# A change to a kernel

A Trainium2 kernel in Tile. Each change is traced through the code before it is run; then its result is given, and at the end why.

## The inputs

The reference program's inputs, by name, type and shape:

~~~text
L0_attn_x: float32 [16, 256, 128]
L0_attn_W_qkv: float32 [128, 384]
L0_attn_ln_gamma: float32 [8]
L0_attn_ln_beta: float32 [8]
L0_attn_W_proj: float32 [128, 128]
L0_attn_b_proj: float32 [128]
L0_ffn_Wqkv: float32 [6, 128, 3072]
L0_ffn_q_scale: float32 [6, 64]
L0_ffn_k_scale: float32 [6, 64]
L0_ffn_Wo: float32 [6, 1024, 128]
L0_ffn_ln_g: float32 [6, 128]
L0_ffn_ln_b: float32 [6, 128]
L0_ffn_W1: float32 [6, 128, 682]
L0_ffn_b1: float32 [6, 682]
L0_ffn_W2: float32 [6, 341, 128]
L0_ffn_b2: float32 [6, 128]
~~~

## The kernel

This version passes the check below.

~~~python
from contextlib import ExitStack
import numpy as np
import concourse.bass as bass
import concourse.tile as tile
from concourse import mybir
from concourse.masks import make_identity
from concourse._compat import with_exitstack
F32 = mybir.dt.float32
FR = mybir.dt.float32r
HP = mybir.dt.float16
BF = mybir.dt.bfloat16
AF = mybir.ActivationFunctionType
ALU = mybir.AluOpType
AX = mybir.AxisListType
PSUM = bass.MemoryType.PSUM
DEPTH = 6
LAYERS = 6
WB = 2
NV = 4
NSUM = 8
LAG_S, LAG_P, LAG_V, LAG_W = 1, 2, 3, 4
OFF_S, OFF_V, OFF_W, OFF_F = 1.1, 0.16, 0.9, 0.0
LOAD_AT = 9
LASTG = 1
TAIL = True
SPLIT = (2, 3, 2, 1)
SPLIT0 = (2, 2, 2, 1, 1)
USE = dict(p=0, t=1, v=1, s=2, w=3, f=3)
LQ0, LH0, LS0, LO0, LN0 = 2, 4, 6, 7, 9
F0 = (0.3, 0.3, 0.6, 0.4, 0.6, 0.3)
NB = 16
NG = 4
GB = 4
H = 16
EPS = 1e-5
CHUNKS = ((0, 128), (128, 128), (256, 85))
QPRE = 2.0
KPRE = 4.0
MASK = 1e30
VPRE = 16.0
WOPRE = 64.0
WPRE = 64.0
@with_exitstack
def kernel_body(
    ctx: ExitStack,
    tc: tile.TileContext,
    x_in,
    w0,
    g0,
    be0,
    wp0,
    bp0,
    wqkv,
    qsc,
    ksc,
    wo,
    lng,
    lnb,
    w1,
    b1,
    w2,
    b2,
    tabs,
    masks,
    out,
):
    nc = tc.nc
    V, S, G, T = nc.vector, nc.scalar, nc.gpsimd, nc.tensor
    dma = nc.sync.dma_start
    const = ctx.enter_context(tc.tile_pool(name="const", bufs=1))
    dpool = ctx.enter_context(tc.tile_pool(name="dram", bufs=1, space=bass.MemoryType.DRAM))
    ident = const.tile([128, 128], F32, name="ident")
    make_identity(nc, ident)
    onesm = const.tile([128, 128], F32, name="onesm")
    G.memset(onesm, 1.0 / 128.0)
    center = const.tile([128, 128], F32, name="center")
    V.tensor_tensor(center, ident, onesm, ALU.subtract)
    epst = const.tile([128, 1], F32, name="epst")
    G.memset(epst, EPS)
    tiny = const.tile([128, 1], F32, name="tiny")
    G.memset(tiny, 1e-36)
    xg = [const.tile([128, GB, 257], F32, name=f"xg{g}") for g in range(NG)]
    for g in range(NG):
        G.memset(xg[g][64:128, :, 0:1], 0.0)
    r1d = [dpool.tile([128, 8, 128], F32, name=f"r1d{g}") for g in range(NG)]
    wpool = ctx.enter_context(tc.tile_pool(name="wpool", bufs=1))
    w2t = wpool.tile([128, 3, 128], F32, name="w2t")
    G.memset(w2t, 0.0)
    b1t = wpool.tile([128, 2, 3], F32, name="b1t")
    G.memset(b1t, 0.0)
    w1hl = wpool.tile([128, 2, 2, 384], FR, name="w1hl")
    wohl = wpool.tile([128, 2, 8, 128], HP, name="wohl")
    b2t = wpool.tile([128, 1], F32, name="b2t")
    wq = [wpool.tile([128, 2, 512], HP, name=f"wqkv{n}") for n in range(6)]
    tqs = {}
    def load_qkv(i, n):
        raw = wpool.tile([128, 512], F32, name="wraw", bufs=2)
        dma(raw, wqkv[i][:, n * 512 : n * 512 + 512])
        S.activation(wq[n][:, 0], raw, AF.Copy, scale=WPRE)
        V.scalar_tensor_tensor(wq[n][:, 1], raw, WPRE, wq[n][:, 0], ALU.mult, ALU.subtract)
    def load_tq(i):
        tq = wpool.tile([128, 2, 2, 2, 2, 32], F32, name="tq", bufs=2)
        raw = wpool.tile([128, 512], F32, name="wraw", bufs=2)
        tab = raw.rearrange("p (s j f g d) -> p s j f g d", s=2, j=2, f=2, g=2)
        dma(tab, tabs)
        raw = wpool.tile([128, 512], F32, name="wraw", bufs=2)
        for s, src in ((0, qsc), (1, ksc)):
            rep = raw[:, s * 64 : s * 64 + 64]
            dma(rep, src[i].partition_broadcast(128))
            for pt in range(2):
                V.tensor_tensor(
                    tq[:, s, pt],
                    tab[:, s, pt],
                    rep.rearrange("p (f o d) -> p f o d", f=2, o=1).to_broadcast([128, 2, 2, 32]),
                    ALU.mult,
                )
        tqs[i] = tq
    def load_wo(i):
        for hb in range(2):
            rawf = wpool.tile([128, 4, 128], F32, name="wraw", bufs=2)
            dma(rawf, wo[i][:, hb * 4 : hb * 4 + 4])
            S.activation(wohl[:, 0, hb * 4 : hb * 4 + 4], rawf, AF.Copy, scale=WOPRE)
            V.scalar_tensor_tensor(
                wohl[:, 1, hb * 4 : hb * 4 + 4], rawf, WOPRE, wohl[:, 0, hb * 4 : hb * 4 + 4], ALU.mult, ALU.subtract
            )
    def column(dst, src):
        dma(dst, src.rearrange("(f o) -> f o", o=1))
    def load_w1(i, bank):
        gb = wpool.tile([128, 2], F32, name="gb", bufs=1)
        column(gb[:, 0:1], lng[i])
        column(gb[:, 1:2], lnb[i])
        for t in range(2):
            raw = wpool.tile([128, 512], F32, name="wraw", bufs=2)
            G.memset(raw[:, 341:384], 0.0)
            dma(raw[:, 0:341], w1[i][:, t * 341 : t * 341 + 341])
            for n, (a, k) in enumerate(CHUNKS):
                column(b1t[0:k, t, n : n + 1], b1[i][t * 341 + a : t * 341 + a + k])
            pm = bank()
            for n in range(3):
                T.matmul(
                    pm[:, n : n + 1], raw[:, n * 128 : n * 128 + 128], gb[:, 1:2], start=(n == 0), stop=(n == 2)
                )
            V.tensor_tensor(b1t[:, t], b1t[:, t], pm[:, 0:3], ALU.add)
            V.tensor_scalar(raw[:, 0:384], raw[:, 0:384], gb[:, 0:1], None, ALU.mult)
            pm = bank()
            T.matmul(pm[:, 0:384], center, raw[:, 0:384], start=True, stop=True)
            S.copy(raw[:, 0:384], pm[:, 0:384])
            V.tensor_copy(w1hl[:, 0, t], raw[:, 0:384])
            G.tensor_tensor(w1hl[:, 1, t], raw[:, 0:384], w1hl[:, 0, t].bitcast(F32), ALU.subtract)
    def load_w2(i):
        for n, (a, k) in enumerate(CHUNKS):
            dma(w2t[0:k, n], w2[i][a : a + k])
        column(b2t, b2[i])
    S.preload_act_table_set("natural_log_exp_and_others")
    def merge(parts):
        todo = []
        for off, n, gen in parts:
            for c in range(n):
                todo.append(((c + off) / n, len(todo), gen))
        for _, _, gen in sorted(todo, key=lambda e: e[:2]):
            next(gen, None)
    def first_attention(p1, p2, p3, pqp, psp0, pop, pyp, ptp=None):
        ptp = ptp or pyp
        def rsqrt(dst, src, scale):
            if dst.shape[1] != 128:
                S.activation(dst, src, AF.Ln, bias=epst, scale=scale)
                S.activation(dst, dst, AF.Exp, scale=-0.5)
                return
            n = dst.shape[1]
            a = p3.tile([128, n], F32, name=f"rqa{n}")
            b = p3.tile([128, n], F32, name=f"rqb{n}")
            V.tensor_scalar(b, src, scale, EPS, ALU.mult, ALU.add)
            S.activation(a, b, AF.Ln)
            S.activation(a, a, AF.Exp, scale=-0.5)
            V.tensor_tensor(b, b, a, ALU.mult)
            V.tensor_tensor(b, b, a, ALU.mult)
            V.tensor_scalar(b, b, -0.5, 1.5, ALU.mult, ALU.add)
            V.tensor_tensor(dst, b, a, ALU.mult)
        def row_stats(xt, pre):
            mu = p3.tile([128, 4], F32, name=f"{pre}mu")
            rs = p3.tile([128, 4], F32, name=f"{pre}rs")
            sq = p3.tile([128, 128], F32, name="sq0")
            for t in range(4):
                S.activation(sq, xt[:, t], AF.Copy, scale=-1.0 / 128.0, accum_out=mu[:, t : t + 1])
            for t in range(4):
                S.activation(sq, xt[:, t], AF.Square, bias=mu[:, t : t + 1], accum_out=rs[:, t : t + 1])
            rsqrt(rs, rs, 1.0 / 128.0)
            return mu, rs
        U = {}
        class Unit:
            pass
        def load_x(u):
            e = U[u] = Unit()
            e.xt = p3.tile([128, 4, 128], F32, name="xt", bufs=5)
            dma(e.xt, x_in[2 * u : 2 * u + 2].rearrange("b (j t) c -> t (b j) c", j=2))
        w0r = p1.tile([128, 384], F32, name="w0r", bufs=1)
        load_x(0)
        dma(w0r, w0)
        wp = p3.tile([128, 2, 128], F32, name="wp", bufs=1)
        for c in range(2):
            dma(wp[c * 64 : c * 64 + 64], wp0)
        gam = p1.tile([128, 8], F32, name="gam", bufs=1)
        bet = p1.tile([128, 8], F32, name="bet", bufs=1)
        bpt = p3.tile([128, 128], F32, name="bpt", bufs=1)
        dma(gam, g0.partition_broadcast(128))
        dma(bet, be0.partition_broadcast(128))
        dma(bpt, bp0.partition_broadcast(128))
        pm = pqp.tile([128, 512], F32, name="pq")
        T.matmul(pm[:, 0:384], onesm, w0r, start=True, stop=True)
        V.tensor_tensor(w0r, w0r, pm[:, 0:384], ALU.subtract)
        w3 = w0r[:, 0:256].rearrange("p (h d) -> p h d", d=8)
        wm = p1.tile([128, 32], F32, name="wm", bufs=1)
        V.tensor_reduce(wm, w3, AX.X, ALU.add)
        V.tensor_scalar(wm, wm, 0.125, None, ALU.mult)
        V.tensor_tensor(w3, w3, wm.unsqueeze(2).to_broadcast([128, 32, 8]), ALU.subtract)
        w0hl = p1.tile([128, 2, 384], FR, name="w0hl", bufs=1)
        V.tensor_copy(w0hl[:, 0], w0r)
        V.tensor_tensor(w0hl[:, 1], w0r, w0hl[:, 0].bitcast(F32), ALU.subtract)
        NV0 = 12
        v0 = [p3.tile([128, 2, 8, 18], HP, name=f"v0_{t}", bufs=1) for t in range(NV0)]
        for t in range(NV0):
            G.memset(v0[t][:, 0, :, 16:18], 1.0)
            G.memset(v0[t][:, 1, :, 16:18], 0.0)
        def stage_load(u):
            if u:
                load_x(u)
            e = U[u]
            _, e.rs = row_stats(e.xt, "a")
            e.rv = p1.tile([128, 4], F32, name="rv")
            V.tensor_scalar(e.rv, e.rs, VPRE, None, ALU.mult)
            yield
            e.xnt = p1.tile([128, 2, 4, 128], FR, name="xnt")
            pt = ptp.tile([128, 4, 128], F32, name="pt" if ptp is not pyp else "py")
            for t in range(4):
                T.transpose(pt[:, t], e.xt[:, t], ident)
            S.copy(e.xnt[:, 0], pt)
            V.tensor_tensor(e.xnt[:, 1], pt, e.xnt[:, 0].bitcast(F32), ALU.subtract)
            G.tensor_tensor(e.xt, e.xt, bpt.unsqueeze(1).to_broadcast([128, 4, 128]), ALU.add)
            yield
        def stage_qkv(u):
            e = U[u]
            e.qk = p1.tile([128, 4, 256], F32, name="qk")
            for t in range(4):
                pq = pqp.tile([128, 512], F32, name="pq")
                for n, (a, b) in enumerate(((0, 0), (0, 1), (1, 0))):
                    T.matmul(pq[:, 0:384], e.xnt[:, a, t], w0hl[:, b], start=(n == 0), stop=(n == 2))
                S.activation(e.qk[:, t], pq[:, 0:256], AF.Copy, scale=e.rs[:, t : t + 1])
                v = v0[(4 * u + t) % NV0]
                pv = pq[:, 256:384].rearrange("p (m e) -> p m e", m=8)
                rv = e.rv[:, t : t + 1]
                S.activation(v[:, 0, :, 0:16], pv, AF.Copy, scale=rv)
                V.scalar_tensor_tensor(v[:, 1, :, 0:16], pv, rv, v[:, 0, :, 0:16], ALU.mult, ALU.subtract)
                yield
            qk3 = e.qk.rearrange("p t (h d) -> p (t h) d", d=8)
            sq = p1.tile([128, 128, 8], F32, name="sqk")
            S.activation(sq, qk3, AF.Square)
            sm = p1.tile([128, 128], F32, name="sm")
            V.tensor_reduce(sm, sq, AX.X, ALU.add)
            rsqrt(sm, sm, 0.125)
            V.tensor_tensor(qk3, qk3, sm.unsqueeze(2).to_broadcast([128, 128, 8]), ALU.mult)
            G.tensor_tensor(qk3, qk3, gam.unsqueeze(1).to_broadcast([128, 128, 8]), ALU.mult)
            G.tensor_tensor(qk3, qk3, bet.unsqueeze(1).to_broadcast([128, 128, 8]), ALU.add)
            yield
        def stage_heads(u):
            e = U[u]
            e.hl = []
            for s in range(2):
                src = e.qk[:, :, s * 128 : s * 128 + 128].rearrange("p t (h d) -> p t h d", d=8)
                hl = p1.tile([128, 4, 16, 4, 8], HP, name=f"hl{s}")
                for t in range(4):
                    hi, lo = hl[:, t, :, 0], hl[:, t, :, 2 if s else 1]
                    S.copy(hi, src[:, t])
                    G.tensor_tensor(lo, src[:, t], hi, ALU.subtract)
                    if s:
                        V.tensor_copy(hl[:, t, :, 1:4:2], hl[:, t, :, 0:3:2])
                    else:
                        V.tensor_copy(hl[:, t, :, 2:4], hl[:, t, :, 0:2])
                tr = p2.tile([128, 4, 4, 128], HP, name=f"tr{s}")
                nc.sync.dma_start_transpose(
                    tr.rearrange("p t i q -> p (t i) q"), hl.rearrange("p t h a d -> p (t h a d)")
                )
                e.hl.append(tr)
                yield
        def stage_soft(u, n2):
            e = U[u]
            p0 = p2.tile([128, 2, 8, 128], F32, name="p0")
            for n in range(2):
                t = 2 * n2 + n
                for jj in range(2):
                    ps = psp0.tile([128, 4, 2, 64], F32, name="ps")
                    for i in range(4):
                        for c in range(2):
                            cols = slice(64 * c, 64 * c + 64)
                            for vp in range(2):
                                r = slice(64 * jj + 32 * vp, 64 * jj + 32 * vp + 32)
                                T.matmul(
                                    ps[64 * vp : 64 * vp + 64, i, c],
                                    e.hl[0][r, t, i, cols],
                                    e.hl[1][r, t, i, cols],
                                    start=True,
                                    stop=True,
                                )
                    nm = p2.tile([128, 8], F32, name="nm0", bufs=4)
                    psf = ps.rearrange("p i c k -> p (i c) k")
                    V.tensor_reduce(nm, psf, AX.X, ALU.max)
                    V.tensor_tensor(
                        p0[:, n, 4 * jj : 4 * jj + 4].rearrange("p i (c k) -> p (i c) k", c=2),
                        psf,
                        nm.unsqueeze(2).to_broadcast([128, 8, 64]),
                        ALU.subtract,
                    )
                    yield
            e.pt = {}
            for n in range(2):
                pf = p0[:, n]
                S.activation(pf, pf, AF.Exp)
                ph = p2.tile([128, 2, 8, 128], HP, name="ph")
                S.copy(ph[:, 0], pf)
                G.tensor_tensor(ph[:, 1], pf, ph[:, 0], ALU.subtract)
                e.pt[n] = p3.tile([128, 16, 128], HP, name="pt0", bufs=3)
                nc.sync.dma_start_transpose(e.pt[n], ph.rearrange("p l m k -> p (l m k)"))
                yield
        def stage_out(u, n2):
            e = U[u]
            for n in range(2):
                t = 2 * n2 + n
                pt0 = e.pt[n]
                v = v0[(4 * u + t) % NV0]
                o0 = p3.tile([128, 2, 8, 8], F32, name="o0")
                for c in range(2):
                    r = slice(64 * c, 64 * c + 64)
                    po = pop.tile([128, 8, 18], F32, name="po")
                    for gm in range(8):
                        p = gm % 4 * 2 + gm // 4
                        for q, (a, b) in enumerate(((0, 0), (0, 1), (1, 0))):
                            T.matmul(po[:, p], pt0[r, a * 8 + gm], v[r, b, p], start=(q == 0), stop=(q == 2))
                    rc = p3.tile([128, 8], F32, name="rc0")
                    V.reciprocal(rc, po[:, :, 16])
                    for hp in range(2):
                        h = slice(64 * hp, 64 * hp + 64)
                        V.tensor_tensor(
                            o0[h, c],
                            po[h, :, hp * 8 : hp * 8 + 8],
                            rc[h].unsqueeze(2).to_broadcast([64, 8, 8]),
                            ALU.mult,
                        )
                yield
                py = pyp.tile([128, 512], F32, name="py")
                T.transpose(py[:, 0:128], o0.rearrange("p c a b -> p (c a b)"), ident)
                ot0 = p3.tile([128, 128], F32, name="ot0")
                S.copy(ot0, py[:, 0:128])
                py = pyp.tile([128, 512], F32, name="py")
                for c in range(2):
                    r = slice(64 * c, 64 * c + 64)
                    for hp in range(2):
                        T.matmul(
                            py[r, 0:128],
                            ot0[r, hp * 64 : hp * 64 + 64],
                            wp[r, hp],
                            start=(hp == 0),
                            stop=(hp == 1),
                        )
                V.scalar_tensor_tensor(e.xt[:, t], py[:, 0:128], 1.0 / VPRE, e.xt[:, t], ALU.mult, ALU.add)
                yield
        def stage_norm(u):
            e = U[u]
            g, hb = divmod(u, 2)
            dma(r1d[g][:, 4 * hb : 4 * hb + 4], e.xt)
            mu, rs = row_stats(e.xt, "b")
            xn = p3.tile([128, 4, 128], F32, name="xn")
            V.tensor_tensor(mu, mu, rs, ALU.mult)
            for t in range(4):
                S.activation(xn[:, t], e.xt[:, t], AF.Identity, bias=mu[:, t : t + 1], scale=rs[:, t : t + 1])
            yield
            pt = ptp.tile([128, 4, 128], F32, name="pt" if ptp is not pyp else "py")
            for t in range(4):
                T.transpose(pt[:, t], xn[:, t], ident)
            pb = pt.rearrange("p (b j) t -> p b (j t)", j=2)
            S.copy(xg[g][0:64, 2 * hb : 2 * hb + 2, 0:256], pb[0:64])
            S.copy(xg[g][64:128, 2 * hb : 2 * hb + 2, 1:257], pb[64:128])
            yield
        NU = 8
        for k in range(2 * NU + LN0):
            parts = []
            for lag, step, off, n, stage in (
                (0, 2, F0[0], 2, stage_load),
                (LH0, 2, F0[1], 2, stage_heads),
                (LQ0, 2, F0[2], 5, stage_qkv),
                (LS0, 1, F0[3], 6, stage_soft),
                (LO0, 1, F0[4], 4, stage_out),
                (LN0, 2, F0[5], 2, stage_norm),
            ):
                m, n2 = divmod(k - lag, 2)
                if 0 <= m < NU and (step == 1 or n2 == 0):
                    parts.append((off, n, stage(m, n2) if step == 1 else stage(m)))
            merge(parts)
            if LAYERS and LOAD_AT < k < LOAD_AT + 7:
                load_qkv(0, k - LOAD_AT - 1)
            if LAYERS and k == LOAD_AT + 7:
                load_tq(0)
                load_wo(0)
                load_w1(0, lambda: pqp.tile([128, 512], F32, name="pq"))
                load_w2(0)
    def layernorm_half(sq, dst, src, bank):
        pm = bank()
        n = src.shape[1]
        T.matmul(pm.rearrange("p (b t) -> p b t", b=n), center, src, start=True, stop=True)
        S.activation(sq, pm, AF.Square)
        pm = bank()
        T.matmul(pm, onesm, sq, start=True, stop=True)
        S.activation(sq, pm, AF.Ln, bias=epst)
        S.activation(sq, sq, AF.Exp, scale=-0.5)
        V.tensor_tensor(
            dst.rearrange("p (b t) -> p b t", b=n), src, sq.rearrange("p (b t) -> p b t", b=n), ALU.mult
        )
    with ExitStack() as st:
        fas = [st.enter_context(tc.tile_pool(name=f"fa{n}", bufs=2)) for n in range(3)]
        fps = [
            st.enter_context(tc.tile_pool(name=f"fp{n}", bufs=k, space=PSUM)) for n, k in enumerate(SPLIT0)
        ]
        first_attention(*fas, *fps)
    banks = [ctx.enter_context(tc.tile_pool(name=f"bank{n}", bufs=k, space=PSUM)) for n, k in enumerate(SPLIT)]
    def bank(kind):
        n = USE[kind]
        return banks[n].tile([128, 512], F32, name=f"bank{n}")
    front = ctx.enter_context(tc.tile_pool(name="front", bufs=WB))
    keep = ctx.enter_context(tc.tile_pool(name="keep", bufs=1))
    work = ctx.enter_context(tc.tile_pool(name="work", bufs=WB))
    identr = keep.tile([128, 128], FR, name="identr")
    V.tensor_copy(identr, ident)
    identb = keep.tile([128, 128], BF, name="identb")
    V.tensor_copy(identb, ident)
    maskf = keep.tile([128, 2, 64], F32, name="maskf")
    dma(maskf, masks)
    maskb = keep.tile([128, 2, 64], BF, name="maskb")
    V.tensor_copy(maskb, maskf)
    vbs = [keep.tile([128, 2, 8, 65], F32, name=f"vb{n}") for n in range(NV)]
    for n in range(NV):
        G.memset(vbs[n][:, :, :, 64:65], WPRE / VPRE)
    vw0 = [keep.tile([128, 8, 65], F32, name=f"vw0_{n}") for n in range(4)]
    for n in (0, 2):
        G.memset(vw0[n], 0.0)
    tiles = {}
    total = LAYERS * 32
    class Tl:
        pass
    def stage_x(t):
        i, r = divmod(t, 32)
        g, r = divmod(r, 8)
        b, j = divmod(r, 2)
        d = tiles[t] = Tl()
        d.t, d.i, d.g, d.b, d.j = t, i, g, b, j
        if j == 0:
            xhl = front.tile([128, 2, 2, 4, 32], HP, name="xhl", bufs=2)
            xb = xg[g][:, b, 0:256].rearrange("p (j w t) -> p j w t", j=2, w=4)[:, :, ::-1]
            S.copy(xhl[:, 0], xb)
            G.tensor_tensor(xhl[:, 1], xb, xhl[:, 0], ALU.subtract)
            d.xhl = xhl.rearrange("p a j s t -> p a j (s t)")
        else:
            d.xhl = tiles[t - 1].xhl
    turns = []
    def turn(k):
        for f in turns[:k]:
            f()
        del turns[:k]
    def turned(src, dst, mb):
        hold = []
        def one(m):
            if m == 0:
                hold.append(bank("t").rearrange("p (m q) -> p m q", q=128))
            tc.keep_in_program_order(T.transpose(hold[0][:, m], src[:, m], ident))
            if m == 3:
                S.copy(dst[:, mb * 4 : mb * 4 + 4], hold[0])
        turns.extend((lambda m=m: one(m)) for m in range(4))
    def project(d, n):
        pp = bank("p")
        for q, (a, c) in enumerate(((0, 0), (0, 1), (1, 0))):
            mm = T.matmul(pp, d.xhl[:, a, d.j], wq[n][:, c], start=(q == 0), stop=(q == 2))
            if q:
                tc.keep_in_program_order(mm)
            turn(2 if q == 1 else 1)
        if d.t % 32 == 31 and d.i + 1 < LAYERS:
            load_qkv(d.i + 1, n)
        return pp
    def stage_p(t):
        d = tiles[t]
        tq = tqs[d.i]
        d.nat = {}
        for s in (1, 0):
            r = front.tile([128, 16], F32, name="r", bufs=3)
            mcs = []
            for hb in range(2):
                pp = project(d, 2 * s + hb)
                p4 = pp.rearrange("p (h f d) -> p h f d", f=2, d=32)
                prod = front.tile([128, 8, 2, 2, 32], F32, name="mc", bufs=2)
                V.tensor_tensor(
                    prod,
                    p4.unsqueeze(3).to_broadcast([128, 8, 2, 2, 32]),
                    tq[:, s, d.j].unsqueeze(1).to_broadcast([128, 8, 2, 2, 32]),
                    ALU.mult,
                )
                mc = front.tile([128, 8, 64], F32, name="sum", bufs=NSUM)
                m2 = prod.rearrange("p h f g d -> p h f (g d)")
                sq = front.tile([128, 8, 64], F32, name="sq")
                S.activation(sq, pp.rearrange("p (h d) -> p h d", d=64), AF.Square)
                V.tensor_reduce(r[:, hb * 8 : hb * 8 + 8], sq, AX.X, ALU.add)
                G.tensor_tensor(mc, m2[:, :, 0], m2[:, :, 1], ALU.add)
                mcs.append(mc)
                if hb == 0:
                    yield
            S.activation(r, r, AF.Ln, bias=tiny)
            S.activation(r, r, AF.Exp, scale=-0.5)
            G.tensor_scalar(r, r, 1e12 / WPRE, None, ALU.min)
            for hb in range(2):
                mc = mcs[hb]
                rb = r[:, hb * 8 : hb * 8 + 8]
                G.tensor_tensor(mc, mc, rb.unsqueeze(2).to_broadcast([128, 8, 64]), ALU.mult)
            d.nat[s] = mcs
            yield
        d.vb = vb = vbs[t % NV]
        for hb in range(2):
            pp = project(d, 4 + hb)
            S.copy(
                vb[:, :, hb * 4 : hb * 4 + 4, 0:64],
                pp.rearrange("p (m a d) -> p a m d", a=2, d=64),
            )
            if hb == 0:
                yield
        d.v31 = work.tile([128, 8, 65], F32, name="v31", bufs=4)
        d.vw2 = work.tile([128, 8, 65], F32, name="vw2", bufs=4)
        d.vw0 = vw0[t % 4]
        dma(d.v31[64:128], vb[0:64, 1])
        dma(d.v31[0:64], vb[64:128, 0])
        for a in range(2):
            dma(d.vw2[64 * a : 64 * a + 64], vb[32:96, a])
            dma(d.vw0[64 * a : 64 * a + 32], vb[96:128, a])
            if d.j:
                dma(d.vw0[64 * a + 32 : 64 * a + 64], tiles[t - 1].vb[0:32, a])
        yield
    def line_up(t):
        if 0 <= t - LAG_S < total:
            d = tiles[t - LAG_S]
            d.kt = front.tile([128, 8, 128], F32, name="kt", bufs=4)
            d.qt = front.tile([128, 8, 128], F32, name="qt", bufs=2)
            for s, dst in ((1, d.kt), (0, d.qt)):
                for hb in range(2):
                    turned(d.nat[s][hb].rearrange("p (m a) d -> p m (a d)", a=2), dst, hb)
        if 0 <= t - LAG_P < total:
            d = tiles[t - LAG_P]
            d.pt = work.tile([128, 8, 128], F32, name="pt", bufs=2)
            for mb in range(2):
                turned(d.p[:, mb * 4 : mb * 4 + 4].rearrange("p m a k -> p m (a k)"), d.pt, mb)
    def stage_s(t):
        d = tiles[t]
        pss = []
        for a in range(2):
            ps = bank("s").rearrange("p (m k) -> p m k", k=64)
            T.matmul(
                ps,
                identb,
                maskb[:, d.j].unsqueeze(1).to_broadcast([128, 8, 64]),
                start=True,
                stop=False,
                skip_group_check=True,
            )
            pss.append(ps)
        for m in range(8):
            for s in range(4):
                for a in range(2):
                    r = slice(64 * a, 64 * a + 64)
                    q = slice(32 * s, 32 * s + 32)
                    n = 2 if s < 3 else 1
                    T.matmul(
                        pss[a][q, m, 0 : 32 * n],
                        d.qt[r, m, q],
                        d.kt[r, m, 32 * s : 32 * s + 32 * n],
                        start=False,
                        stop=False,
                        skip_group_check=True,
                    )
                if s == 3 and d.j:
                    for a in range(2):
                        r = slice(64 * a, 64 * a + 64)
                        T.matmul(
                            pss[a][q, m, 32:64],
                            d.qt[r, m, q],
                            tiles[t - 1].kt[r, m, 0:32],
                            start=False,
                            stop=False,
                            skip_group_check=True,
                        )
        nms = []
        for a in range(2):
            nm = work.tile([128, 8], FR, name="nm", bufs=4)
            V.tensor_reduce(nm, pss[a], AX.X, ALU.max, negate=True)
            nms.append(nm)
        yield
        d.p = work.tile([128, 8, 2, 64], F32, name="p", bufs=2)
        for a in range(2):
            T.matmul(
                pss[a],
                identr,
                nms[a].unsqueeze(2).to_broadcast([128, 8, 64]),
                start=False,
                stop=True,
                skip_group_check=True,
            )
            S.activation(d.p[:, :, a], pss[a], AF.Exp)
        yield
    def drain():
        for _ in range(6):
            turn(4)
            yield
    def stage_v(t):
        d = tiles[t]
        ohl = work.tile([128, 2, 8, 2, 64], HP, name="ohl", bufs=2)
        vv = {
            (0, 0): d.vb[:, 0],
            (2, 1): d.vb[:, 1],
            (0, 1): d.v31,
            (2, 0): d.v31,
            (1, 0): d.vw2,
            (1, 1): d.vw2,
            (3, 0): d.vw0,
            (3, 1): d.vw0,
        }
        for mb in range(2):
            po = [bank("v")[:, 0:260].rearrange("p (m d) -> p m d", d=65) for a in range(2)]
            for m in range(4):
                for s in range(4):
                    for a in range(2):
                        r = slice(64 * a, 64 * a + 64)
                        q = slice(32 * s, 32 * s + 32)
                        mm = mb * 4 + m
                        T.matmul(po[a][q, m], d.pt[r, mm, q], vv[s, a][r, mm], start=True, stop=True)
            of = work.tile([128, 4, 2, 64], F32, name="of", bufs=2)
            for a in range(2):
                rc = work.tile([128, 4], F32, name="rc", bufs=4)
                V.reciprocal(rc, po[a][:, :, 64])
                V.tensor_tensor(
                    of[:, :, a], po[a][:, :, 0:64], rc.unsqueeze(2).to_broadcast([128, 4, 64]), ALU.mult
                )
            h = slice(mb * 4, mb * 4 + 4)
            S.copy(ohl[:, 0, h], of)
            G.tensor_tensor(ohl[:, 1, h], of, ohl[:, 0, h], ALU.subtract)
            if mb:
                d.ot = work.tile([128, 2, 8, 128], HP, name="ot", bufs=2)
                nc.sync.dma_start_transpose(
                    d.ot.rearrange("p l m q -> p (l m) q"), ohl.rearrange("p l m a d -> p (l m a d)")
                )
            yield
    def stage_w(t):
        d = tiles[t]
        py = bank("w")
        n = 0
        for m in range(8):
            for l, e in ((0, 0), (0, 1), (1, 0)):
                T.matmul(py[:, 0:128], wohl[:, e, m], d.ot[:, l, m], start=(n == 0), stop=(n == 23))
                n += 1
        yv = py[:, 0:128].rearrange("p (s t) -> p s t", t=32)
        for a in range(2):
            r = slice(64 * a, 64 * a + 64)
            c0 = 128 * d.j + a
            xv = xg[d.g][r, d.b, c0 : c0 + 128].rearrange("p (w t) -> p w t", t=32)[:, ::-1]
            V.scalar_tensor_tensor(xv, yv[r], 1.0 / (VPRE * WOPRE), xv, ALU.mult, ALU.add)
        if t % 32 == 31 and d.i + 1 < LAYERS:
            load_wo(d.i + 1)
        yield
    def emit_out(b, nb):
        g, k = divmod(b, GB)
        n = 2 * nb
        pool, name, bufs = (front, "sum", NSUM) if b >= NB - 2 else (work, "of", 2)
        r1 = pool.tile([128, 4, 128], F32, name=name, bufs=bufs)[:, 0:n]
        dma(r1, r1d[g][:, 2 * k : 2 * k + n])
        pool, name, bufs = (front, "sum", NSUM) if b >= NB - 2 else (work, "gt", 1)
        yt = pool.tile([128, 12 if name == "gt" else 4, 128], F32, name=name, bufs=bufs)[:, 0:n]
        for a in range(2):
            r = slice(64 * a, 64 * a + 64)
            pm = bank("p")[:, 0:256].rearrange("p (t c) -> p t c", c=64)[:, 0:n]
            for t in range(n):
                c0 = t % 2 * 128 + a
                T.transpose(pm[:, t], xg[g][r, k + t // 2, c0 : c0 + 128], ident[r, r])
            V.tensor_tensor(yt[:, :, r], pm, r1[:, :, r], ALU.add)
        dma(out[b : b + nb].rearrange("b (j t) c -> t (b j) c", j=2), yt)
    def stage_f(i, b, nb):
        last = i == LAYERS - 1
        final = b + nb == NB
        w = 256 * nb
        turn = []
        def psum():
            kind = "f"
            if last and b == NB - 1:
                turn.append(0)
                kind = "tvf"[len(turn) % 3]
            elif last and b >= NB - 2 * LASTG:
                kind = "p"
            return bank(kind)[:, 0:w]
        g, k = divmod(b, GB)
        if last and b == NB - 1:
            xhl = front.tile([128, 2, 512], FR, name="mc", bufs=2)[:, :, 0:w]
            xf = front.tile([128, 512], F32, name="sum", bufs=NSUM)[:, 0:w]
        else:
            xhl = work.tile([128, 2, 512], FR, name="xnhl", bufs=1)[:, :, 0:w]
            xf = None
        gt = work.tile([128, 3, 512], F32, name="gt", bufs=1)[:, :, 0:w]
        if xf is None:
            xf = gt[:, 1]
        layernorm_half(gt[:, 0], xf, xg[g][:, k : k + nb, 0:256], psum)
        S.copy(xhl[:, 0], xf)
        V.tensor_tensor(xhl[:, 1], xf, xhl[:, 0].bitcast(F32), ALU.subtract)
        yield
        def proj(t, n):
            pm = psum()
            for q, (a, c) in enumerate(((0, 0), (0, 1), (1, 0))):
                T.matmul(pm, w1hl[:, c, t, n * 128 : n * 128 + 128], xhl[:, a], start=(q == 0), stop=(q == 2))
            return pm
        for n in range(3):
            pm = proj(1, n)
            S.activation(gt[:, n], pm, AF.Identity, bias=b1t[:, 1, n : n + 1])
            if n < 2:
                yield
        gi = S.activation(gt, gt, AF.Gelu)
        if not (last and final):
            with tc.issue_after(gi.ins), tc.high_priority():
                S.preload_act_table_set("natural_log_exp_and_others")
        yield
        for n in range(3):
            pm = proj(0, n)
            V.scalar_tensor_tensor(gt[:, n], pm, b1t[:, 0, n : n + 1], gt[:, n], ALU.add, ALU.mult)
            if n < 2:
                yield
        if final and not last:
            load_w1(i + 1, lambda: bank("f"))
        yield
        pm = psum()
        for n in range(3):
            T.matmul(pm, w2t[:, n], gt[:, n], start=(n == 0), stop=(n == 2))
        yv = pm.rearrange("p (b t) -> p b t", b=nb)
        for a in range(2):
            r = slice(64 * a, 64 * a + 64)
            xv = xg[g][r, k : k + nb, a : a + 256]
            V.scalar_tensor_tensor(xv, yv[r], b2t[r], xv, ALU.add, ALU.add)
        if final and not last:
            load_w2(i + 1)
        if last:
            emit_out(b, nb)
        yield
    ffn = None
    for t in range(total + LAG_W + 8 if LAYERS else 0):
        if t == 0:
            stage_x(0)
        if t + 1 < total:
            if (t + 1) % 32 == 0:
                load_tq((t + 1) // 32)
            stage_x(t + 1)
        line_up(t)
        parts = []
        if t >= total:
            parts.append((0.0, 6, drain()))
        for lag, off, n, stage in (
            (0, 0.0, 6, stage_p),
            (LAG_S, OFF_S, 2, stage_s),
            (LAG_V, OFF_V, 2, stage_v),
            (LAG_W, OFF_W, 1, stage_w),
        ):
            if 0 <= t - lag < total:
                parts.append((off, n, stage(t - lag)))
        f = t - LAG_W - 4
        if TAIL and f == total - 6:
            parts.append((OFF_F, 8, stage_f(LAYERS - 1, NB - 2, 1)))
        if TAIL and f == total - 4:
            ffn = stage_f(LAYERS - 1, NB - 1, 1)
        elif 0 <= f < total and f % 4 == 0:
            ffn = stage_f(f // 32, f // 4 % 8 * 2, 2)
        if ffn:
            parts.append((OFF_F, 2, ffn))
        merge(parts)
    if not LAYERS:
        for hg in range(2 * NG):
            emit_out(2 * hg, 2)
def _constants():
    f = np.float32
    half = np.arange(0, 64, 2, dtype=f)
    inv_freq = (f(1.0) / np.power(f(10000.0), (half / f(64)).astype(f))).astype(f)
    t = np.arange(256, dtype=f)
    ang = (t[:, None] * inv_freq[None, :]).astype(f)
    cos = np.cos(ang.astype(np.float64))
    sin = np.sin(ang.astype(np.float64))
    base = ((half + f(0.4 * 64)) / f(1.4 * 64)).astype(f).astype(np.float64)
    power = ((t - 128) / 16).astype(np.float64)
    scale = base[None, :] ** power[:, None]
    tabs = np.zeros((128, 2, 2, 2, 2, 32), f)
    order = np.concatenate([np.arange(32 * w, 32 * w + 32) for w in (3, 2, 1, 0)])
    for pt in range(2):
        rows = pt * 128 + order
        for s in range(2):
            m = scale[rows] * QPRE if s == 0 else KPRE / scale[rows]
            tabs[:, s, pt, 0, 0] = tabs[:, s, pt, 1, 1] = cos[rows] * m
            tabs[:, s, pt, 0, 1] = sin[rows] * m
            tabs[:, s, pt, 1, 0] = -sin[rows] * m
    i = np.arange(32)[:, None]
    k = np.arange(32)[None, :]
    both = np.concatenate([k > i, k < i], 1)
    first = np.concatenate([k > i, k < 32 + 0 * i], 1)
    masks = np.stack([np.concatenate([both] * 3 + [last]) for last in (first, both)], 1)
    return {"tabs": tabs, "masks": np.where(masks, -MASK, 0.0).astype(f)}
_INS = [
    "L0_attn_x",
    "L0_attn_W_qkv",
    "L0_attn_ln_gamma",
    "L0_attn_ln_beta",
    "L0_attn_W_proj",
    "L0_attn_b_proj",
    "L0_ffn_Wqkv",
    "L0_ffn_q_scale",
    "L0_ffn_k_scale",
    "L0_ffn_Wo",
    "L0_ffn_ln_g",
    "L0_ffn_ln_b",
    "L0_ffn_W1",
    "L0_ffn_b1",
    "L0_ffn_W2",
    "L0_ffn_b2",
]
_OUTS = [((16, 256, 128), "float32")]
def kernel(**inputs):
    import concourse.bacc as _bacc
    from concourse.bass_utils import run_bass_kernel_spmd as _run
    nc = _bacc.Bacc("TRN2", target_bir_lowering=False, num_devices=1)
    arrays, args = {}, []
    def add(name, a):
        a = np.ascontiguousarray(a)
        arrays[name] = a
        args.append(nc.dram_tensor(name, a.shape, mybir.dt.from_np(a.dtype), kind="ExternalInput").ap())
    for name in _INS:
        a = np.asarray(inputs[name])
        if name == "L0_attn_W_proj":
            a = a.reshape(8, 2, 8, 128).transpose(0, 2, 1, 3).reshape(64, 2, 128)
        if name == "L0_ffn_Wo":
            a = a.reshape(DEPTH, 8, 128, 128).transpose(0, 2, 1, 3)
        add(f"in_{name}_dram", a)
    for name, a in _constants().items():
        add(f"const_{name}_dram", a)
    for i, (shape, dtype) in enumerate(_OUTS):
        dt = mybir.dt.from_np(np.dtype(dtype))
        args.append(nc.dram_tensor(f"out_{i}_dram", shape, dt, kind="ExternalOutput").ap())
    with tile.TileContext(nc, schedule_with_timeline_sim=True) as tc:
        kernel_body(tc, *args)
    r = _run(nc, [arrays], core_ids=[0])
    got = tuple(r.results[0][f"out_{i}_dram"] for i in range(len(_OUTS)))
    return got[0]
~~~

## The check

Each version is built for the chip and then run in the instruction-level simulator with its race detector on. The run must end, and the outputs must be finite and agree with the reference within bounds. A version can fail by a data race, a semaphore race, a deadlock, NaN or inf, wrong values, a read of memory that it has not written, or a refusal by the build. The simulator fills memory that was never written with NaN and refuses most reads of bytes that still belong to an earlier tile. Tile gives a tile its slot at its first write; tiles of one tag take their slots in the order in which the code first writes them, while other ready work may be reordered; a deadlock over slots is found when the kernel is built.

## Change 1, to the kernel above

~~~diff
--- before.py
+++ after.py
@@ -18,11 +18,11 @@
 WB = 2
 NV = 4
 NSUM = 8
-LAG_S, LAG_P, LAG_V, LAG_W = 1, 2, 3, 4
-OFF_S, OFF_V, OFF_W, OFF_F = 1.1, 0.16, 0.9, 0.0
+LAG_S, LAG_P, LAG_V, LAG_W = 1, 2, 3, 5
+AT_P = tuple(c / 6 for c in range(6))
+AT_E, AT_V, AT_W, AT_S, AT_F = (0.05, 0.21), (0.1, 0.43), (0.26,), (0.72,), (0.23, 0.55, 0.9)
 LOAD_AT = 9
 LASTG = 1
-TAIL = True
 SPLIT = (2, 3, 2, 1)
 SPLIT0 = (2, 2, 2, 1, 1)
 USE = dict(p=0, t=1, v=1, s=2, w=3, f=3)
@@ -40,6 +40,8 @@
 VPRE = 16.0
 WOPRE = 64.0
 WPRE = 64.0
+W1PRE = 32.0
+W1PRE = 32.0
 @with_exitstack
 def kernel_body(
     ctx: ExitStack,
@@ -88,7 +90,7 @@
     G.memset(w2t, 0.0)
     b1t = wpool.tile([128, 2, 3], F32, name="b1t")
     G.memset(b1t, 0.0)
-    w1hl = wpool.tile([128, 2, 2, 384], FR, name="w1hl")
+    w1hl = wpool.tile([128, 2, 2, 384], HP, name="w1hl")
     wohl = wpool.tile([128, 2, 8, 128], HP, name="wohl")
     b2t = wpool.tile([128, 1], F32, name="b2t")
     wq = [wpool.tile([128, 2, 512], HP, name=f"wqkv{n}") for n in range(6)]
@@ -141,15 +143,20 @@
                     pm[:, n : n + 1], raw[:, n * 128 : n * 128 + 128], gb[:, 1:2], start=(n == 0), stop=(n == 2)
                 )
             V.tensor_tensor(b1t[:, t], b1t[:, t], pm[:, 0:3], ALU.add)
+            if t == 0:
+                V.tensor_scalar(b1t[:, 0], b1t[:, 0], W1PRE, None, ALU.mult)
             V.tensor_scalar(raw[:, 0:384], raw[:, 0:384], gb[:, 0:1], None, ALU.mult)
             pm = bank()
             T.matmul(pm[:, 0:384], center, raw[:, 0:384], start=True, stop=True)
             S.copy(raw[:, 0:384], pm[:, 0:384])
-            V.tensor_copy(w1hl[:, 0, t], raw[:, 0:384])
-            G.tensor_tensor(w1hl[:, 1, t], raw[:, 0:384], w1hl[:, 0, t].bitcast(F32), ALU.subtract)
+            S.activation(w1hl[:, 0, t], raw[:, 0:384], AF.Copy, scale=W1PRE)
+            V.scalar_tensor_tensor(
+                w1hl[:, 1, t], raw[:, 0:384], W1PRE, w1hl[:, 0, t], ALU.mult, ALU.subtract
+            )
     def load_w2(i):
         for n, (a, k) in enumerate(CHUNKS):
             dma(w2t[0:k, n], w2[i][a : a + k])
+        V.tensor_scalar(w2t, w2t, 1.0 / W1PRE, None, ALU.mult)
         column(b2t, b2[i])
     S.preload_act_table_set("natural_log_exp_and_others")
     def merge(parts):
@@ -159,6 +166,24 @@
                 todo.append(((c + off) / n, len(todo), gen))
         for _, _, gen in sorted(todo, key=lambda e: e[:2]):
             next(gen, None)
+    def merge_at(parts):
+        todo = [(at, k, gen) for k, (places, gen) in enumerate(parts) for at in places]
+        for _, _, gen in sorted(todo, key=lambda e: e[:2]):
+            next(gen, None)
+    last_pe = []
+    def pin(made):
+        if last_pe:
+            tc.add_manual_dep(
+                made.ins,
+                last_pe[0].name,
+                mybir.DependencyInfo(mybir.DependencyClass.NoSync, mybir.DependencyReason.DATA),
+                reason="pin",
+            )
+        last_pe[:] = [made.ins]
+    def mul(*args, **how):
+        pin(T.matmul(*args, **how))
+    def flip(*args):
+        pin(T.transpose(*args))
     def first_attention(p1, p2, p3, pqp, psp0, pop, pyp, ptp=None):
         ptp = ptp or pyp
         def rsqrt(dst, src, scale):
@@ -401,18 +426,6 @@
                 load_wo(0)
                 load_w1(0, lambda: pqp.tile([128, 512], F32, name="pq"))
                 load_w2(0)
-    def layernorm_half(sq, dst, src, bank):
-        pm = bank()
-        n = src.shape[1]
-        T.matmul(pm.rearrange("p (b t) -> p b t", b=n), center, src, start=True, stop=True)
-        S.activation(sq, pm, AF.Square)
-        pm = bank()
-        T.matmul(pm, onesm, sq, start=True, stop=True)
-        S.activation(sq, pm, AF.Ln, bias=epst)
-        S.activation(sq, sq, AF.Exp, scale=-0.5)
-        V.tensor_tensor(
-            dst.rearrange("p (b t) -> p b t", b=n), src, sq.rearrange("p (b t) -> p b t", b=n), ALU.mult
-        )
     with ExitStack() as st:
         fas = [st.enter_context(tc.tile_pool(name=f"fa{n}", bufs=2)) for n in range(3)]
         fps = [
@@ -468,16 +481,14 @@
         def one(m):
             if m == 0:
                 hold.append(bank("t").rearrange("p (m q) -> p m q", q=128))
-            tc.keep_in_program_order(T.transpose(hold[0][:, m], src[:, m], ident))
+            flip(hold[0][:, m], src(m), ident)
             if m == 3:
                 S.copy(dst[:, mb * 4 : mb * 4 + 4], hold[0])
         turns.extend((lambda m=m: one(m)) for m in range(4))
     def project(d, n):
         pp = bank("p")
         for q, (a, c) in enumerate(((0, 0), (0, 1), (1, 0))):
-            mm = T.matmul(pp, d.xhl[:, a, d.j], wq[n][:, c], start=(q == 0), stop=(q == 2))
-            if q:
-                tc.keep_in_program_order(mm)
+            mul(pp, d.xhl[:, a, d.j], wq[n][:, c], start=(q == 0), stop=(q == 2))
             turn(2 if q == 1 else 1)
         if d.t % 32 == 31 and d.i + 1 < LAYERS:
             load_qkv(d.i + 1, n)
@@ -544,18 +555,19 @@
             d.qt = front.tile([128, 8, 128], F32, name="qt", bufs=2)
             for s, dst in ((1, d.kt), (0, d.qt)):
                 for hb in range(2):
-                    turned(d.nat[s][hb].rearrange("p (m a) d -> p m (a d)", a=2), dst, hb)
+                    nat = d.nat[s][hb].rearrange("p (m a) d -> p m (a d)", a=2)
+                    turned(lambda m, nat=nat: nat[:, m], dst, hb)
         if 0 <= t - LAG_P < total:
             d = tiles[t - LAG_P]
             d.pt = work.tile([128, 8, 128], F32, name="pt", bufs=2)
             for mb in range(2):
-                turned(d.p[:, mb * 4 : mb * 4 + 4].rearrange("p m a k -> p m (a k)"), d.pt, mb)
+                turned(lambda m, mb=mb: d.p[:, mb * 4 + m].rearrange("p a k -> p (a k)"), d.pt, mb)
     def stage_s(t):
         d = tiles[t]
         pss = []
         for a in range(2):
             ps = bank("s").rearrange("p (m k) -> p m k", k=64)
-            T.matmul(
+            mul(
                 ps,
                 identb,
                 maskb[:, d.j].unsqueeze(1).to_broadcast([128, 8, 64]),
@@ -570,7 +582,7 @@
                     r = slice(64 * a, 64 * a + 64)
                     q = slice(32 * s, 32 * s + 32)
                     n = 2 if s < 3 else 1
-                    T.matmul(
+                    mul(
                         pss[a][q, m, 0 : 32 * n],
                         d.qt[r, m, q],
                         d.kt[r, m, 32 * s : 32 * s + 32 * n],
@@ -581,7 +593,7 @@
                 if s == 3 and d.j:
                     for a in range(2):
                         r = slice(64 * a, 64 * a + 64)
-                        T.matmul(
+                        mul(
                             pss[a][q, m, 32:64],
                             d.qt[r, m, q],
                             tiles[t - 1].kt[r, m, 0:32],
@@ -594,10 +606,14 @@
             nm = work.tile([128, 8], FR, name="nm", bufs=4)
             V.tensor_reduce(nm, pss[a], AX.X, ALU.max, negate=True)
             nms.append(nm)
-        yield
+        d.scores = pss, nms
+        yield
+    def stage_e(t):
+        d = tiles[t]
+        pss, nms = d.scores
         d.p = work.tile([128, 8, 2, 64], F32, name="p", bufs=2)
         for a in range(2):
-            T.matmul(
+            mul(
                 pss[a],
                 identr,
                 nms[a].unsqueeze(2).to_broadcast([128, 8, 64]),
@@ -606,10 +622,11 @@
                 skip_group_check=True,
             )
             S.activation(d.p[:, :, a], pss[a], AF.Exp)
-        yield
+            yield
     def drain():
-        for _ in range(6):
-            turn(4)
+        for c in range(6):
+            if len(turns) > 4 * (5 - c):
+                turn(4)
             yield
     def stage_v(t):
         d = tiles[t]
@@ -632,7 +649,7 @@
                         r = slice(64 * a, 64 * a + 64)
                         q = slice(32 * s, 32 * s + 32)
                         mm = mb * 4 + m
-                        T.matmul(po[a][q, m], d.pt[r, mm, q], vv[s, a][r, mm], start=True, stop=True)
+                        mul(po[a][q, m], d.pt[r, mm, q], vv[s, a][r, mm], start=True, stop=True)
             of = work.tile([128, 4, 2, 64], F32, name="of", bufs=2)
             for a in range(2):
                 rc = work.tile([128, 4], F32, name="rc", bufs=4)
@@ -655,7 +672,7 @@
         n = 0
         for m in range(8):
             for l, e in ((0, 0), (0, 1), (1, 0)):
-                T.matmul(py[:, 0:128], wohl[:, e, m], d.ot[:, l, m], start=(n == 0), stop=(n == 23))
+                mul(py[:, 0:128], wohl[:, e, m], d.ot[:, l, m], start=(n == 0), stop=(n == 23))
                 n += 1
         yv = py[:, 0:128].rearrange("p (s t) -> p s t", t=32)
         for a in range(2):
@@ -679,7 +696,7 @@
             pm = bank("p")[:, 0:256].rearrange("p (t c) -> p t c", c=64)[:, 0:n]
             for t in range(n):
                 c0 = t % 2 * 128 + a
-                T.transpose(pm[:, t], xg[g][r, k + t // 2, c0 : c0 + 128], ident[r, r])
+                flip(pm[:, t], xg[g][r, k + t // 2, c0 : c0 + 128], ident[r, r])
             V.tensor_tensor(yt[:, :, r], pm, r1[:, :, r], ALU.add)
         dma(out[b : b + nb].rearrange("b (j t) c -> t (b j) c", j=2), yt)
     def stage_f(i, b, nb):
@@ -697,32 +714,45 @@
             return bank(kind)[:, 0:w]
         g, k = divmod(b, GB)
         if last and b == NB - 1:
-            xhl = front.tile([128, 2, 512], FR, name="mc", bufs=2)[:, :, 0:w]
+            xhl = front.tile([128, 2, 2, 512], HP, name="mc", bufs=2)[:, :, 0, 0:w]
             xf = front.tile([128, 512], F32, name="sum", bufs=NSUM)[:, 0:w]
         else:
-            xhl = work.tile([128, 2, 512], FR, name="xnhl", bufs=1)[:, :, 0:w]
+            xhl = work.tile([128, 2, 512], HP, name="xnhl", bufs=1)[:, :, 0:w]
             xf = None
         gt = work.tile([128, 3, 512], F32, name="gt", bufs=1)[:, :, 0:w]
         if xf is None:
             xf = gt[:, 1]
-        layernorm_half(gt[:, 0], xf, xg[g][:, k : k + nb, 0:256], psum)
+        src, sq = xg[g][:, k : k + nb, 0:256], gt[:, 0]
+        pm = psum()
+        mul(pm.rearrange("p (b t) -> p b t", b=nb), center, src, start=True, stop=True)
+        S.activation(sq, pm, AF.Square)
+        yield
+        pm = psum()
+        mul(pm, onesm, sq, start=True, stop=True)
+        S.activation(sq, pm, AF.Ln, bias=epst)
+        S.activation(sq, sq, AF.Exp, scale=-0.5)
+        V.tensor_tensor(
+            xf.rearrange("p (b t) -> p b t", b=nb), src, sq.rearrange("p (b t) -> p b t", b=nb), ALU.mult
+        )
         S.copy(xhl[:, 0], xf)
-        V.tensor_tensor(xhl[:, 1], xf, xhl[:, 0].bitcast(F32), ALU.subtract)
+        V.tensor_tensor(xhl[:, 1], xf, xhl[:, 0], ALU.subtract)
+        yield
         yield
         def proj(t, n):
             pm = psum()
             for q, (a, c) in enumerate(((0, 0), (0, 1), (1, 0))):
-                T.matmul(pm, w1hl[:, c, t, n * 128 : n * 128 + 128], xhl[:, a], start=(q == 0), stop=(q == 2))
+                mul(pm, w1hl[:, c, t, n * 128 : n * 128 + 128], xhl[:, a], start=(q == 0), stop=(q == 2))
             return pm
         for n in range(3):
             pm = proj(1, n)
-            S.activation(gt[:, n], pm, AF.Identity, bias=b1t[:, 1, n : n + 1])
+            S.activation(gt[:, n], pm, AF.Identity, bias=b1t[:, 1, n : n + 1], scale=1.0 / W1PRE)
             if n < 2:
                 yield
         gi = S.activation(gt, gt, AF.Gelu)
         if not (last and final):
             with tc.issue_after(gi.ins), tc.high_priority():
                 S.preload_act_table_set("natural_log_exp_and_others")
+        yield
         yield
         for n in range(3):
             pm = proj(0, n)
@@ -734,7 +764,7 @@
         yield
         pm = psum()
         for n in range(3):
-            T.matmul(pm, w2t[:, n], gt[:, n], start=(n == 0), stop=(n == 2))
+            mul(pm, w2t[:, n], gt[:, n], start=(n == 0), stop=(n == 2))
         yv = pm.rearrange("p (b t) -> p b t", b=nb)
         for a in range(2):
             r = slice(64 * a, 64 * a + 64)
@@ -746,7 +776,7 @@
             emit_out(b, nb)
         yield
     ffn = None
-    for t in range(total + LAG_W + 8 if LAYERS else 0):
+    for t in range(total + LAG_W if LAYERS else 0):
         if t == 0:
             stage_x(0)
         if t + 1 < total:
@@ -756,25 +786,26 @@
         line_up(t)
         parts = []
         if t >= total:
-            parts.append((0.0, 6, drain()))
-        for lag, off, n, stage in (
-            (0, 0.0, 6, stage_p),
-            (LAG_S, OFF_S, 2, stage_s),
-            (LAG_V, OFF_V, 2, stage_v),
-            (LAG_W, OFF_W, 1, stage_w),
+            parts.append((AT_P, drain()))
+        for lag, places, stage in (
+            (0, AT_P, stage_p),
+            (LAG_P, AT_E, stage_e),
+            (LAG_V, AT_V, stage_v),
+            (LAG_W, AT_W, stage_w),
+            (LAG_S, AT_S, stage_s),
         ):
             if 0 <= t - lag < total:
-                parts.append((off, n, stage(t - lag)))
+                parts.append((places, stage(t - lag)))
         f = t - LAG_W - 4
-        if TAIL and f == total - 6:
-            parts.append((OFF_F, 8, stage_f(LAYERS - 1, NB - 2, 1)))
-        if TAIL and f == total - 4:
-            ffn = stage_f(LAYERS - 1, NB - 1, 1)
-        elif 0 <= f < total and f % 4 == 0:
-            ffn = stage_f(f // 32, f // 4 % 8 * 2, 2)
-        if ffn:
-            parts.append((OFF_F, 2, ffn))
-        merge(parts)
+        if f == total - 6:
+            parts.append(([c / 12 for c in range(12)], stage_f(LAYERS - 1, NB - 2, 1)))
+        elif f == total - 5:
+            parts.append(([0.3 + c / 18 for c in range(12)], stage_f(LAYERS - 1, NB - 1, 1)))
+        elif 0 <= f < total - 4:
+            if f % 4 == 0:
+                ffn = stage_f(f // 32, f // 4 % 8 * 2, 2)
+            parts.append((AT_F if f < total - 8 else AT_P, ffn))
+        merge_at(parts)
     if not LAYERS:
         for hg in range(2 * NG):
             emit_out(2 * hg, 2)
~~~

### Trace

1. The hunks, in order.
   - Constants: `LAG_W` 4 to 5; `OFF_*` and `TAIL` go; `AT_P, AT_E, AT_V, AT_W, AT_S, AT_F` arrive; `W1PRE = 32.0` is set twice.
   - `w1hl` becomes HP.
   - `load_w1` scales `b1t[:, 0]` and writes hi/lo at 32x; `load_w2` scales `w2t` by 1/32.
   - New `merge_at`, `pin`, `mul`, `flip`; `layernorm_half` is inlined into `stage_f`.
   - `turned` takes a function of `m`; `project` uses `mul`.
   - `stage_s` is split, and new `stage_e` runs at lag 2 on the `s` banks; `drain` is gated.
   - `stage_f`: HP `xhl`, more yields, scale 1/W1PRE.
   - Main loop: `range(total + LAG_W)`, new tail placement.

2. Names. Removed `layernorm_half`, `TAIL` and `OFF_*` had users only in `stage_f` and the main loop, both rewritten. `merge` stays for `first_attention`. The doubled `W1PRE` is harmless.

3. Does the pin edge point the right way? `tc.add_manual_dep(made.ins, last_pe[0].name, ...)` puts the later instruction first. `tc.issue_after(ins)` is described as adding an edge to `ins` from each later instruction, so "from" is the later one and "to" the earlier. The edges run backwards in trace order and form no cycle. The edge is NoSync, between TensorE instructions only. The Trainium skill's tensor engine page states that MATMULs start and complete in program order. PE never reads PSUM, so no operand value crosses such an edge.

4. Late read of `d.p`. `line_up(t)` now runs before `stage_e(t-2)` creates `d.p`. Does the lambda see the right `d`? `d` is assigned first for `LAG_S`, then for `LAG_P`. The first group binds `nat=nat`; the second reads the final `d`, which is `tiles[t - LAG_P]`. Turns per iteration are 16 + 8 = 24. Each `project` takes 1 + 2 + 1 = 4, six times. Turns 16 to 23 fall at places 0.667 and 0.833; `stage_e` writes `d.p` at 0.05 and 0.21. Closed.

5. First trips. At t=1 there are 16 turns, used at places 0, 1/6, 1/3, 1/2, and `stage_s(0)` follows at 0.72 with `qt` and `kt` complete. At t=2 `stage_e(0)` reads `d.scores`, set at t=1. The mid-trip pattern is the same.

6. Drain. At t=192 there are 24 turns: 24>20, 20>16, down to 4>0, four per step. At t=193 only `LAG_P` adds 8: c=0..3 test 8>20, 8>16, 8>12, 8>8, all false; c=4 and c=5 run 4 each, after `stage_e(191)` at 0.05 and 0.21. `stage_v(191)` comes at t=194. Nothing is left over.

7. Score banks: pool `bank2` has 2 buffers. `stage_s(u)` takes both at iteration u+1, 0.72, and `stage_e(u)` ends them at u+2, 0.21. `stage_s(u+1)` takes them at u+2, 0.72, so release precedes reuse. Does anything clear their written bits in between? The mask matmul with `start=True` covers all 128 partitions of its bank, and the later ones use `start=False`. The two `a` row groups write separate banks. `nm` has 4 slots for 2 per tile. Closed.

8. Other PSUM pools. `t` and `v` share 3 slots. A `t` tile opens and closes within one `project` or one `turn(4)`, and the `v` pair closes within its segment, so at most two are live. `bank3` has one slot: `stage_w` and each `stage_f` psum are evacuated in their own segment, the separate `Square` and `Ln` segments included. Can the unpinned `load_w1` matmuls tie a knot? They keep `bank3` first-write order, and both pin edges and slot edges point to earlier trace positions. No cycle.

9. SBUF slots under the new lag. `ot(u)` is written at u+3, 0.43, and read by `stage_w(u)` at u+5, 0.26; `ot(u+2)` is written at u+5, 0.43, so 2 buffers suffice. `pt(u)` is written at u+2 from 0.667 and read until u+3, 0.43; `pt(u+2)` comes at u+4. `p` is written at 0.05 and read by 0.833 of one iteration. `v31`, `vw2` and `vbs` live from u, 0.667 or 0.833, to u+3, 0.43, with four each. `sum`: four old plus at most four new equals `NSUM`.

10. Yields of `stage_f`: one after `Square`, two after `xhl`, two in the gate loop, two after Gelu, two in the value loop, one after the `load_w1` point, one at the end: 11. `AT_F` gives 3 x 4 = 12 resumes. For f=184,185, `AT_P` gives 12. The two tail lists have 12 each. Every generator completes.

11. FFN input order. For f, tiles f..f+3 finish `stage_w` at iteration f+8, and `stage_f` starts at f+9. It ends by f+12, while the next layer's `stage_x(f+32)` runs at iteration f+31. Within a layer edge, f=28 ends at iteration 40 with `load_w1(1)` and `load_w2(1)` after their last readers; f=32 starts at 41.

12. Tail. f = t - 9, last t is 196. f=186 is t=195: batch 14 needs tiles 188 and 189, whose last `stage_w` is at t=194. f=187 is t=196: batch 15 needs tile 191, whose `stage_w` is at t=196, place 0.26, ahead of the first place 0.3. Batch 12 ran at t=193,194 with `gt` and `xnhl`, one slot each; batch 14 starts after it, and batch 15 after batch 14. All 16 batches are emitted, and nothing later needs Exp after the final Gelu.

13. Scaling. Value path: pm is 32 x W1x, plus 32 b1, times gelu gives 32h; `w2t` at 1/32 restores it. Gate path: `scale=1.0 / W1PRE` with `b1t[:, 1]` unscaled is correct. Does the bias scaling compound over layers? DMA rewrites rows 0:k each load; pad rows 85:128 of column 2 hold zero plus a zero product, times 32 is zero. `w2t` pad rows stay zero, and its live rows are reloaded before scaling. The first load goes the same way.

14. Precision. hi+lo in fp16 keeps about 22 bits, and the dropped lo x lo is near 2^-22. Normalised x is of order 1 to 10, and weights of ordinary size times 32 are far below fp16's maximum. The subnormal floor costs about 3e-8 in x. Real weight magnitudes are not printed, a small residual risk.

15. Operand legality. Both matmul operands are fp16 with an fp32 output of at most 512 columns in one bank. ACT and DVE write fp16 only to SBUF, so PSUM's 4-byte write rule is untouched. GpSimd gains no PSUM operand. The `mc` alias is 2x2x512x2 = 4096 bytes, equal to the `prod` tile's 1024x4. `[:, :, 0, 0:w]` gives [128, 2, 256]. `w1hl` and `xnhl` shrink, so space falls.

16. No step found a failure. The riskiest new access is the deferred read of `d.p` by turns queued before it exists; it closes on `AT_E` ending at 0.21 ahead of turn 16 at 0.667, and on the gated `drain` at t=193. Remaining doubt is the builder's handling of a very long pin chain, and fp16 range. The forecast is a pass.

Verdict before the run: it passes the check (chance of passing: 88 in 100).

### Result

The version passed the check. It also gave the right result on a Trainium2 chip.

## Why change 1 passed

A near version deadlocked:

~~~text
DeadlockException: Deadlock detected!
Tile gt_68604 (needed by I-68607, InstActivation from kernel.py::729) is waiting for a slot of tag 'gt' (without tag= or offset=, a tile's tag is its name) of pool 'work' (bufs=1); all of that tag's slots are held by gt_68375.
If the tiles on a line above must be live at the same time, raise bufs= for their tag or give some of them another tag.
  line 879, in kernel: with tile.TileContext(nc, schedule_with_timeline_sim=True) as tc:
~~~

From that version to this one:

~~~diff
--- before.py
+++ after.py
@@ -24,5 +24,4 @@
 LOAD_AT = 9
 LASTG = 1
-TAIL = True
 SPLIT = (2, 3, 2, 1)
 SPLIT0 = (2, 2, 2, 1, 1)
@@ -778,5 +777,5 @@
         yield
     ffn = None
-    for t in range(total + LAG_W + 8 if LAYERS else 0):
+    for t in range(total + LAG_W if LAYERS else 0):
         if t == 0:
             stage_x(0)
@@ -799,12 +798,12 @@
                 parts.append((places, stage(t - lag)))
         f = t - LAG_W - 4
-        if TAIL and f == total - 6:
+        if f == total - 6:
             parts.append(([c / 12 for c in range(12)], stage_f(LAYERS - 1, NB - 2, 1)))
-        if TAIL and f == total - 4:
-            ffn = stage_f(LAYERS - 1, NB - 1, 1)
-        elif 0 <= f < total and f % 4 == 0:
-            ffn = stage_f(f // 32, f // 4 % 8 * 2, 2)
-        if ffn:
-            parts.append((AT_F, ffn))
+        elif f == total - 5:
+            parts.append(([0.3 + c / 18 for c in range(12)], stage_f(LAYERS - 1, NB - 1, 1)))
+        elif 0 <= f < total - 4:
+            if f % 4 == 0:
+                ffn = stage_f(f // 32, f // 4 % 8 * 2, 2)
+            parts.append((AT_F if f < total - 8 else AT_P, ffn))
         merge_at(parts)
     if not LAYERS:
~~~

The tail of `stage_f` is the tightest place. `gt` has `bufs=1`, and `pin` ties each TensorE instruction made through `mul` or `flip` behind the one so made before it.

A generator needs 11 resumes. The near version gave batch 12 three per iteration, so six were done after f=184 and 185. At f=186 `stage_f(LAYERS - 1, NB - 2, 1)` began at place 0, before batch 12's next resume at 0.23. Its `S.activation(sq, pm, AF.Square)` needs `gt`, still held for batch 12's value loop and `w2t` matmuls. Those are traced later, so the pins put them behind batch 14's `onesm` matmul, which reads that Square. Each waits for the other.

The message names `gt_68604`, needed by an InstActivation, and `gt_68375` as holder; that these are batches 14 and 12 is likely, from the only overlap in the trip count.

This version resumes batch 12 by `AT_F if f < total - 8 else AT_P`: six at f=184 and six at 185, so it ends before f=186. Batch 14 fits its 12 places in that iteration, and batch 15 follows at f=187.

The kernel before the change overlapped the same batches. Its `stage_f` matmuls were unpinned, and batch 14 drew on `bank("p")`, so batch 12's value loop and `w2t` matmuls could finish first. The rule comes from the code and the message.

The trace in hindsight. The forecast was right. Step 12 decided it, with the counts of step 10: batch 12 ends at t=194, before batch 14 takes the single `gt`. It did not say that the pins make the near version's overlap fatal.

Step 8 is false in "`bank3` has one slot: `stage_w` and each `stage_f` psum": batch 14 takes `bank("p")`, and batch 15 goes through `"tvf"`, so only some of its tiles are in `bank3`.

Step 16 names the read of `d.p` as the "riskiest new access", which is a ranking and not a checked fact; that read does close as the step says, but the near run broke on `gt`.

Step 14 rested on weight magnitudes not printed. The result settles that range doubt for the test's inputs, and the doubt over the long pin chain.

To carry over. When matmuls are pinned to trace order, count each generator's resumes against its places per iteration, and check that it makes its last use of a one-slot tile that it holds across a yield before the next generator first writes that tile's tag, above all where the tail changes the pace.
